# A change to a kernel

A Trainium2 kernel in raw Bass. Each change is traced through the code before it is run; then its result is given, and at the end why.

## The inputs

From the reference program:

~~~python
kernel_name = 'mk_vit_tower_postln_d1_tok_img1024_r4_55f55a'
~~~

The reference program's inputs, by name, type and shape:

~~~text
x: float32 [64, 3, 96, 96]
L0_tok_W: float32 [256, 768]
L0_tok_b: float32 [256]
L0_tok_cls_token: float32 [1, 1, 256]
L0_tok_pos_embed: float32 [1, 37, 256]
L0_attn_gamma: float32 [256]
L0_attn_W_qkv: float32 [256, 1536]
L0_attn_b_qkv: float32 [1536]
L0_attn_W_a: float32 [256, 1024]
L0_attn_b_a: float32 [1024]
L0_attn_W_out: float32 [512, 256]
L0_attn_b_out: float32 [256]
L0_ffn_phi_w: float32 [2048, 256]
L0_ffn_phi_b: float32 [2048]
L0_ffn_expert_w: float32 [64, 256, 256]
L0_ffn_expert_b: float32 [64, 256]
~~~

## The kernel

This version passes the check below. Parts that the changes do not touch are left out, as marked.

~~~python
import concourse.bass as bass
from concourse import mybir
from contextlib import ExitStack
import math
def vit_tower_kernel(nc, x, tok_w, tok_b, cls_token, pos_embed, gamma, w_qkv, b_qkv, w_a, b_a,
                     w_out, b_out, phi_w, phi_b, expert_w, expert_b, out):
    f32, bf16 = mybir.dt.float32, mybir.dt.bfloat16
    ALU, ACT, AX = mybir.AluOpType, mybir.ActivationFunctionType, mybir.AxisListType
    ds = bass.ds
    NP = 128
    BANK = 512
    IMGS, CIN, IMG, _ = x.shape
    D = tok_w.shape[0]
    T = pos_embed.shape[1]
    PATCH = 16
    SIDE = IMG // PATCH
    KD = D // NP
    TOK = IMGS * T
# ... lines 19 to 21 left out
    XP = XB * SIDE
    PH = SIDE // 2
    INNER = w_out.shape[0]
    NC = INNER // NP
    DH = 64
    GI = 3
    GT = GI * T
    NG = -(-IMGS // GI)
    NPT = 6
    PT = 408
    TP = PT * NPT
    assert TP >= NG * GT and NG % 2 == 0
    NS = phi_w.shape[0]
    NE = expert_w.shape[0]
    SL = NS // NE
    SC = NS // NP
    EC = NP // SL
    HS = NS // 2
    HE = NE // 2
    TT = -(-TOK // NP)
    LASTR = TOK - (TT - 1) * NP
    assert TT % 2 == 1 and TP >= TT * NP
    EPS = 1e-5
# ... lines 45 to 47 left out
    with ctx:
        def sem(name):
            return ctx.enter_context(nc.semaphore(name))
        WORDS = 53200
        arena = ctx.enter_context(nc.sbuf_tensor("arena", [NP, WORDS], f32))
        PS = ctx.enter_context(nc.psum_tensor("PS", [NP, 8, BANK], f32))
        class Region:
            def __init__(self, start, end):
                self.at, self.end = start, end
            def take(self, *shape):
                n = math.prod(shape)
                a = arena[:, self.at:self.at + n]
                self.at += n
                assert self.at <= self.end, (self.at, self.end)
                if len(shape) == 1:
                    return a
                names = [f"d{i}" for i in range(len(shape))]
                return a.rearrange(f"p ({' '.join(names)}) -> p {' '.join(names)}",
                                   **{names[i]: shape[i] for i in range(1, len(shape))})
        keep = Region(0, WORDS)
        ident = keep.take(NP)
        ones = keep.take(NP)
        mask = keep.take(GT)
        gam = keep.take(KD)
        neghalf = keep.take(1)
# ... lines 73 to 78 stand in the diff
        qkst = [keep.take(2, GT) for _ in range(AB)]
# ... lines 80 to 85 stand in the diff
        h0T_at = keep.at
        h0T = keep.take(KD, TP)
        outT_at = keep.at
        outT = keep.take(NC, TP)
        xnT_at = keep.at
        xnT = keep.take(KD, TP)
        big_at = keep.at
        ra = Region(big_at, WORDS)
        xnat = [ra.take(CIN, PATCH, IMG) for _ in range(2)]
        patchT = [ra.take(KC, SIDE, XP) for _ in range(2)]
# ... lines 96 to 110 left out
        xst = [rn.take(KD, GT) for _ in range(2)]
        wv = rn.take(KD, INNER)
        raw = h0T
        rb = Region(big_at, WORDS)
        pha = rb.take(3, TP)
        cum = rb.take(2, TP)
        mag = rb.take(2, TP)
        qk = [rb.take(2, TP) for _ in range(2)]
        inv = cum[:, 0]
        rc = Region(big_at, WORDS)
# ... lines 121 to 155 stand in the diff
        d_wc = [sem(f"d_wc{i}") for i in range(2)]
        d_wo, d_phi, d_eb = sem("d_wo"), sem("d_phi"), sem("d_eb")
        d_h0, d_wv = sem("d_h0"), sem("d_wv")
        d_v = [sem(f"d_v{i}") for i in range(2)]
        d_qk = [sem(f"d_qk{i}") for i in range(2)]
        d_grp = [sem(f"d_grp{i}") for i in range(AB)]
# ... lines 162 to 168 stand in the diff
        wt_tr, wt_cp, pos_pre, pos_tr, pos_cp = sem("wt_tr"), sem("wt_cp"), sem("pos_pre"), sem("pos_tr"), sem("pos_cp")
        x_ord = [sem(f"x_ord_{name}") for name in ("act", "dve", "pool")]
        xt_tr, xt_act, xt_dve = sem("xt_tr"), sem("xt_act"), sem("xt_dve")
        pt_mm, h0_cp, h0_cls = sem("pt_mm"), sem("h0_cp"), sem("h0_cls")
        n_sq, n_mm, n_mx, n_ln, n_rs, n_nw, n_xn = (sem(s) for s in ("n_sq", "n_mm", "n_mx", "n_ln", "n_rs", "n_nw", "n_xn"))
        pj_mm, pj_cp = sem("pj_mm"), sem("pj_cp")
        c_chain, c_m2, c_raw, c_lm, c_ex, c_ln, c_t, c_s, c_mx, c_il, c_inv, c_nw, c_qk = (
            sem(s) for s in ("c_chain", "c_m2", "c_raw", "c_lm", "c_ex", "c_ln", "c_t", "c_s", "c_mx", "c_il", "c_inv",
                             "c_nw", "c_qk"))
        sc_step = sem("sc_step")
        a_s, a_scp, a_mk, a_o, a_ocp = (sem(s) for s in ("a_s", "a_scp", "a_mk", "a_o", "a_ocp"))
# ... lines 180 to 198 stand in the diff
        def link(eng, ins, semaphore, value):
            ins.then_inc(semaphore, 1)
            eng.wait_ge(semaphore, value)
        def staggered(eng, n, front, back):
            front(0, 0, 0)
            with eng.Fori(0, (n - 1) // 2) as i:
# ... lines 205 to 228 left out
        def tiles(eng, n, body):
            with eng.Fori(0, n // 2) as i:
                body(2 * i, 0, i)
                body(2 * i + 1, 1, i)
            if n % 2:
                body(n - 1, 0, n // 2)
# ... lines 235 to 245 left out
        def _(sp):
# ... lines 247 to 291 left out
            for c in range(NC):
# ... lines 293 to 301 left out
                def load_group(gi, b, d):
# ... lines 303 to 305 left out
                    sp.dma_start(vst[b][0:GT], v_dram[ds(gi * GT, GT), c * NP:(c + 1) * NP]).then_inc(d_grp[b], 16)
# ... lines 307 to 309 left out
            sp.dma_start(bo, b_out.rearrange("(a n) -> a n", a=1).to_broadcast([NP, D])).then_inc(d_wo, 16)
            sp.wait_ge(a_ocp, 2 + NC * NG)
            def copy_out(t, par, d=None):
                sp.wait_ge(o_mm, t + 1)
                sp.dma_start(ost[par], outT[:, :, ds(t * NP, NP)]).then_inc(d_ost[par], 16)
# ... lines 315 to 363 stand in the diff
            for semaphore, n in CREDITS:
                pool.sem_inc(semaphore, n)
            g.memset(b3f, 0.0).then_inc(s_const, 1)
            g.memset(ident, 0.0).then_inc(s_pool, 1)
            g.memset(mask, float(DH) ** -0.5).then_inc(s_pool, 1)
            pool.wait_ge(s_pool, 2)
            g.affine_select(out=ident, in_=ident, compare_op=ALU.not_equal, fill=1.0, base=0,
                            pattern=[[-1, NP]], channel_multiplier=1).then_inc(s_const, 1)
            g.memset(bias3, 0.0).then_inc(s_const, 1)
            g.memset(ones3, 1.0).then_inc(s_const, 1)
# ... lines 374 to 378 left out
            g.affine_select(out=mask, in_=mask, compare_op=ALU.is_ge, fill=0.0, base=0,
                            pattern=[[1, GT]], channel_multiplier=-1).then_inc(s_pool, 1)
            pool.wait_ge(s_pool, 3)
            m3 = mask.rearrange("p (b t) -> p b t", t=T)
            g.affine_select(out=m3, in_=m3, compare_op=ALU.is_ge, fill=0.0, base=0,
                            pattern=[[-T, GI], [0, T]], channel_multiplier=1).then_inc(s_pool, 1)
# ... lines 385 to 391 left out
            def apply_masks(c):
                base = c * NG
                def apply_mask(gi, b, d):
# ... lines 395 to 398 left out
                    g.tensor_tensor(smk[par][0:GT], sraw[par][0:GT], mask[0:GT].unsqueeze(1).to_broadcast([GT, 2, GT]),
                                    ALU.mult).then_inc(a_mk, 1)
                by_fours(pool, apply_mask, 0, NG)
            for c in range(NC):
                if c:
                    apply_masks(c - 1)
                pool.wait_ge(c_qk, 3 * (c + 1))
                pool.dma_start(qk_dram[c].rearrange("s p n -> p s n"), qk[c % 2]).then_inc(d_qk[c % 2], 16)
            apply_masks(NC - 1)
            pool.wait_ge(a_ocp, 2 + NC * NG)
# ... lines 409 to 459 stand in the diff
            for j in range(3):
                act.wait_ge(wt_tr, j + 1)
                a.activation(tokWT[:, 2 * j:2 * j + 2, :].rearrange("p k e -> p (k e)"), PS[:, j, :], ACT.Copy
                             ).then_inc(wt_cp, 1)
            def patch_copies(q, par, d=None):
                act.wait_ge(pt_mm, 4 * q + 4)
                for u in range(0, 2 * KC, 2):
                    act.wait_ge(xt_tr, q * (2 * KC) + u + 25)
                    a.activation(patchT[par][:, u // 2, 0:PH, :].rearrange("p w r -> p (w r)"),
                                 PS[:, u % 4, 0:PH * XP], ACT.Copy).then_inc(xt_act, 1)
# ... lines 470 to 485 left out
            def project_copies(c):
# ... lines 487 to 495 left out
                with act.Fori(0, NPT) as n:
                    cols = ds(n * PT, PT)
# ... lines 498 to 586 left out
            for j in range(2 * KD * 2):
                act.wait_ge(ph_tr, j + 1)
                k, s = j // 4, j % 4
                a.activation(phiT[:, k, s * BANK:(s + 1) * BANK], PS[:, s, :], ACT.Copy).then_inc(ph_cp, 1)
            def keep_h1(t, par, rows=NP):
                act.wait_ge(o_h, t + 3)
                a.activation(h1[0:rows, ds(t, 1), :], hn[par][0:rows].unsqueeze(1), ACT.Copy).then_inc(o_hc, 1)
                act.wait_ge(o_tr, t + 3)
                a.activation(h1T[:, :, ds(t * NP, rows)],
                             PS[:, 6 + par, 0:D].rearrange("p (k n) -> p k n", k=KD)[:, :, 0:rows], ACT.Copy
                             ).then_inc(o_tc, 1)
            act.wait_ge(s_pad, 1)
            with act.Fori(0, TT // 2) as i:
# ... lines 600 to 634 stand in the diff
            dve.wait_ge(d_pos, 48)
            v.tensor_tensor(pos_nat[0:T], pos_nat[0:T], pos_add[0:T], ALU.add).then_inc(pos_pre, 1)
            dve.wait_ge(d_gam, 16)
            link(dve, v.tensor_scalar(gam, gam, math.sqrt(D), None, ALU.mult), s_setup, 1)
            dve.wait_ge(pos_tr, 1)
            v.tensor_copy(posT.rearrange("p k t -> p (k t)"), PS[:, 3, 0:KD * T]).then_inc(pos_cp, 1)
            dve.wait_ge(pos_cp, 1)
            def patch_copies(q, par, d=None):
# ... lines 643 to 647 left out
                for j in range(4):
                    e, half = j // 2, j % 2
# ... lines 650 to 653 left out
                    add = posT[:, e, 1:T].rearrange("p (s w) -> p s w", s=SIDE)
                    for s in range(SIDE):
                        ins = v.tensor_tensor(dst[:, s, :, half * PH:(half + 1) * PH], src[:, s],
# ... lines 657 to 736 left out
            def out_stats(t, par, d=None):
                dve.wait_ge(o_h, t + 1)
                dve.wait_ge(o_mm, t + 3)
                link(dve, v.tensor_tensor(yst[par], PS[:, 4 + par, 0:D], bo, ALU.add), o_y, t + 3)
                v.bn_stats(bn6[par], yst[par]).then_inc(o_bn, 1)
                wait_apart(dve, o_bn, 2 * t + 1)
                link(dve, v.bn_aggr(stat[par][:, 0:2], bn6[par]), o_bn, 2 * t + 2)
                v.tensor_scalar(stat[par][:, 2:3], stat[par][:, 1:2], EPS, None, ALU.add).then_inc(o_ve, 1)
            def out_norm(t, par, d=None):
                dve.wait_ge(o_rs, t + 1)
                dve.wait_ge(o_hc, t + 1)
                dve.wait_ge(o_tr, t + 1)
# ... lines 749 to 825 stand in the diff
            pe.wait_ge(d_tokw, 16)
            pe.wait_ge(s_const, 9)
            for kc in range(KC):
                for e in range(KD):
                    ins = t_.transpose(PS[:, kc // 2, (kc % 2) * D + e * NP:(kc % 2) * D + (e + 1) * NP],
                                       tokW[:, e, kc * NP:(kc + 1) * NP], ident)
                if kc % 2:
                    ins.then_inc(wt_tr, 1)
            pe.wait_ge(pos_pre, 1)
            for k in range(KD):
                ins = t_.transpose(PS[:, 3, k * T:(k + 1) * T], pos_nat[0:T, k * NP:(k + 1) * NP], ident[0:T, 0:T])
# ... lines 837 to 839 left out
            def patches(q, par, d):
                for done in x_ord:
                    pe.wait_ge(done, 2 * q + 2)
                for u in range(2 * KC):
                    kc, half = u // 2, u % 2
                    pe.wait_ge(xt_act if u % 2 == 0 else xt_dve, 6 * q + u // 2 + 1)
                    for w in range(PH):
                        ins = t_.transpose(PS[:, u % 4, w * XP:(w + 1) * XP], xord[par][0:XP, kc, half * PH + w],
# ... lines 848 to 851 left out
                for j in range(4):
                    e, half = j // 2, j % 2
                    pe.wait_ge(h0_cp, 4 * q + j + 1)
                    for kc in range(KC):
                        ins = t_.matmul(PS[:, 4 + j, 0:PH * XP], tokWT[:, kc, e * NP:(e + 1) * NP],
# ... lines 857 to 923 left out
            for k in range(KD):
                for s in range(4):
                    if k:
                        pe.wait_ge(ph_cp, s + 1)
                    for b in range(4):
                        ins = t_.transpose(PS[:, s, b * NP:(b + 1) * NP], phi_nat[:, 4 * s + b, k * NP:(k + 1) * NP], ident)
                    ins.then_inc(ph_tr, 1)
            pe.wait_ge(d_wo, 32)
            def out_product(t, par, d):
# ... lines 933 to 935 left out
                for k in range(KD):
                    t_.matmul(PS[:, 4 + par, k * NP:(k + 1) * NP], hst[par][:, k], ident, start=k == 0, stop=False,
                              skip_group_check=True)
                for c in range(NC):
                    ins = t_.matmul(PS[:, 4 + par, 0:D], ost[par][:, c], wo[:, c], start=False, stop=c == NC - 1,
                                    skip_group_check=True)
                ins.then_inc(o_mm, 1)
            def out_transpose(t, par, d=None):
                pe.wait_ge(o_h, t + 3)
                pe.wait_ge(o_tc, t + 1)
                for k in range(KD):
                    ins = t_.transpose(PS[:, 6 + par, k * NP:(k + 1) * NP], hn[par][:, k * NP:(k + 1) * NP], ident)
                ins.then_inc(o_tr, 1)
            out_product(0, 0, 0)
            out_product(1, 1, 0)
            with pe.Fori(0, TT // 2 - 1) as i:
                out_product(2 * i + 2, 0, i + 1)
                out_transpose(2 * i, 0)
                out_product(2 * i + 3, 1, i + 1)
                out_transpose(2 * i + 1, 1)
            out_product(TT - 1, 0, TT // 2)
# ... lines 957 to 1059 stand in the diff
def kernel(**inputs):
    import numpy as _np
    import concourse.bacc as _bacc
    from concourse import mybir as _mybir
    from concourse.bass_utils import run_bass_kernel_spmd as _run
    nc = _bacc.Bacc("TRN2", target_bir_lowering=False, num_devices=1)
# ... lines 1066 to 1075 left out
~~~

## The check

Each version is built for the chip and then run in the instruction-level simulator with its race detector on. The run must end, and the outputs must be finite and agree with the reference within bounds. A version can fail by a data race, a semaphore race, a deadlock, NaN or inf, wrong values, a read of memory that it has not written, or a refusal by the build. The simulator fills memory that was never written with NaN and refuses most reads of bytes that still belong to an earlier tile. The race detector takes semaphore waits and drains, with what follows from them, as order. Queue order serves between TensorE's matmuls and transposes, except in the row-tile case below; on another engine it does not order a compute instruction's write after an earlier compute instruction's read, whatever the distance. It also counts as data races, when nothing orders them, two engines on one PSUM bank and 32-partition quadrant, reads included; two matmuls from different row tiles of one tiling mode into one bank and quadrant; and two Pool instructions in which different Q7 cores both read or both write the same 16 partitions, the cores being counted from each operand's start partition. A wait on an engine's compute instruction covers its earlier compute instructions. Most reads of SBUF or PSUM bytes last written under another tensor's name are refused, padding included.

## Change 1, to the kernel above

~~~diff
--- before.py
+++ after.py
@@ -73,6 +73,7 @@
         bias3 = keep.take((NS + INNER) // 2).bitcast(bf16)
         ones3 = keep.take(NP // 2).bitcast(bf16)
         zeros3 = keep.take(NP // 2).bitcast(bf16)
+        attn_at = keep.at
         wc = [keep.take(KD, 4, NP) for _ in range(2)]
         bc = [keep.take(5) for _ in range(2)]
         AB = 4
@@ -80,6 +81,7 @@
         vst = [keep.take(NP) for _ in range(AB)]
         sraw = [keep.take(2, GT) for _ in range(2)]
         smk = [keep.take(2, GT) for _ in range(2)]
+        attn_end = keep.at
         stat = [keep.take(4) for _ in range(2)]
         bn6 = [keep.take(6) for _ in range(2)]
         terms = keep.take(2, 2, IMGS)
@@ -121,35 +123,44 @@
         phiT = rc.take(KD, NS)
         phi_nat = rc.take(SC, D)
         xs = phi_nat
+        lgs_at = rc.at
         wo = rc.take(NC, D)
+        ost = [rc.take(NC, NP) for _ in range(2)]
+        lgs_end = rc.at
         bo = rc.take(D)
         h1 = rc.take(TT, D)
         h1T = rc.take(KD, TP)
-        ost = [rc.take(NC, NP) for _ in range(2)]
         hst = [rc.take(KD, NP) for _ in range(2)]
         yst = [rc.take(D) for _ in range(2)]
         hn = [rc.take(D) for _ in range(2)]
-        chunk_sel = rc.take(NP)
-        smx = rc.take(NE)
+        smx = rc.take(HE)
         ssum = [rc.take(HE) for _ in range(2)]
         est = rc.take(SC, 5)
         ebn = rc.take(SC, 6)
         xtT = [rc.take(KD, NP) for _ in range(2)]
+        mxn = rc.take(2, TT, SL)
+        cmx = rc.take(TT, SL)
+        dn_b = rc.take(HS)
+        rl = Region(lgs_at, lgs_end)
+        lgs = [rl.take(HS) for _ in range(2)]
         rd = Region(xnT_at, big_at)
-        dl = [rd.take(HS) for _ in range(2)]
-        dn = [rd.take(HS) for _ in range(2)]
-        yt = Region(xnT_at, big_at).take(SC, D)
+        dl = [rd.take(HS) for _ in range(3)]
+        dn = [rd.take(HS), dn_b]
+        re_ = Region(attn_at, attn_end)
+        ebb = re_.take(SC, D)
         rf = Region(h0T_at, xnT_at)
         WEB = 5
         we = [rf.take(KD, EC, D) for _ in range(WEB)]
-        eb = rf.take(SC, D)
+        yt = rf.take(SC, D)
         rg = Region(h0T_at, xnT_at)
-        cl = [rg.take(NS) for _ in range(2)]
         cn = [rg.take(NS) for _ in range(2)]
         ct = [rg.take(SC, NP) for _ in range(2)]
+        rh = Region(xnT_at, big_at)
+        lc = [rh.take(NS) for _ in range(2)] + [Region(attn_at, attn_end).take(NS)]
         h0_dram = nc.dram_tensor("h0_scratch", (KD, NP, TP), f32, kind="Internal").ap()
         v_dram = nc.dram_tensor("v_scratch", (NG * GT, INNER), f32, kind="Internal").ap()
         qk_dram = nc.dram_tensor("qk_scratch", (NC, 2, NP, TP), f32, kind="Internal").ap()
+        lg_dram = nc.dram_tensor("lg_scratch", (TT, 2, NP, HS), f32, kind="Internal").ap()
         waited = sem("waited")
         d_tokw, d_pos, d_gam, d_b3 = sem("d_tokw"), sem("d_pos"), sem("d_gam"), sem("d_b3")
         d_x = [sem(f"d_x{i}") for i in range(2)]
@@ -162,7 +173,6 @@
         v_st, v_mm, v_cp = sem("v_st"), sem("v_mm"), sem("v_cp")
         c_sq, c_ph = sem("c_sq"), sem("c_ph")
         d_ost = [sem(f"d_ost{i}") for i in range(2)]
-        d_hst = [sem(f"d_hst{i}") for i in range(2)]
         d_we = [sem(f"d_we{i}") for i in range(WEB)]
         d_st = [sem(f"d_st{i}") for i in range(2)]
         s_const, s_pool, s_act, s_setup, s_pad = sem("s_const"), sem("s_pool"), sem("s_act"), sem("s_setup"), sem("s_pad")
@@ -180,19 +190,29 @@
         ph_tr, ph_cp = sem("ph_tr"), sem("ph_cp")
         o_mm, o_y, o_bn, o_ve, o_rs, o_h, o_hc, o_tr, o_tc = (
             sem(s) for s in ("o_mm", "o_y", "o_bn", "o_ve", "o_rs", "o_h", "o_hc", "o_tr", "o_tc"))
-        m_lg, m_max, m_sub, m_exp, m_sum, m_rc, m_dn, m_x, x_cp = (
-            sem(s) for s in ("m_lg", "m_max", "m_sub", "m_exp", "m_sum", "m_rc", "m_dn", "m_x", "x_cp"))
+        m_lg, m_cp, m_max, m_sub, m_exp, m_sum, m_rc, m_dn, m_x, x_cp = (
+            sem(s) for s in ("m_lg", "m_cp", "m_max", "m_sub", "m_exp", "m_sum", "m_rc", "m_dn", "m_x", "x_cp"))
+        d_lgs = [sem(f"d_lgs{i}") for i in range(2)]
         e_bn, e_ve, e_rs, e_nb, e_th, e_tr, e_tc, e_mm, e_cp = (
             sem(s) for s in ("e_bn", "e_ve", "e_rs", "e_nb", "e_th", "e_tr", "e_tc", "e_mm", "e_cp"))
-        f_lg, f_max, f_sub, f_exp, f_sum, f_rc, f_cn, f_tr, f_tc, f_y, f_yb, f_bn, f_ve, f_rs, f_o = (
-            sem(s) for s in ("f_lg", "f_max", "f_sub", "f_exp", "f_sum", "f_rc", "f_cn", "f_tr", "f_tc", "f_y", "f_yb",
+        d_lc = [sem(f"d_lc{i}") for i in range(3)]
+        f_cm, f_sub, f_exp, f_sum, f_rc, f_cn, f_tr, f_tc, f_y, f_yb, f_bn, f_ve, f_rs, f_o = (
+            sem(s) for s in ("f_cm", "f_sub", "f_exp", "f_sum", "f_rc", "f_cn", "f_tr", "f_tc", "f_y", "f_yb",
                              "f_bn", "f_ve", "f_rs", "f_o"))
         CREDITS = [(xt_tr, 24), (xt_act, 2), (xt_dve, 2), (pt_mm, 8), (h0_cp, 4), (n_mm, 2), (n_mx, 2), (pj_cp, 4),
                    (v_mm, 2), (v_cp, 2), (d_v[0], 16), (d_v[1], 16), (a_scp, 1), (a_mk, 2), (a_o, AB), (a_ocp, 2),
-                   (o_mm, 2), (o_y, 2), (o_h, 2), (o_hc, 2), (o_tr, 2), (o_tc, 2),
-                   (m_lg, 2), (m_sub, 2), (m_dn, 2), (m_x, 2), (e_tc, 2), (e_mm, 2), (e_cp, 2),
-                   (f_lg, 2), (f_sub, 1), (f_cn, 4), (f_tr, 8), (f_tc, 2), (f_y, 2), (f_yb, 2),
-                   (d_st[0], 16), (d_st[1], 16)]
+                   (o_mm, 2), (o_y, 2), (o_h, 2), (o_hc, 2), (o_tr, 2), (o_tc, 2)]
+        HALF_TILES = 2 * TT
+        HC = SC // 2
+        EXPERT_TILE = [TT + 2 + 2 * j for j in range(HC)]
+        assert EXPERT_TILE[-1] < HALF_TILES
+        def need(eng, semaphore, value):
+            if value > 0:
+                eng.wait_ge(semaphore, value)
+        def logit_pair(n):
+            return n % 2 if n < TT else 0
+        def logit_prior(n):
+            return n - 2 if n < TT else n - 1
         def wait_apart(eng, semaphore, value):
             eng.wait_ge(semaphore, value)
             eng.sem_inc(waited, 1)
@@ -315,49 +335,53 @@
                 sp.dma_start(hst[par], h0_dram.rearrange("k p n -> p k n")[:, :, ds(t * NP, NP)]).then_inc(d_ost[par], 16)
             tiles(sp, TT, copy_out)
             sp.wait_ge(o_mm, 2 + TT)
-            sp.wait_ge(s_pad, 1)
             def load_we(c):
                 for k in range(KD):
                     sp.dma_start(we[c % WEB][:, k],
                                  expert_w[c * EC:(c + 1) * EC, k * NP:(k + 1) * NP, :].rearrange("e p h -> p e h")
                                  ).then_inc(d_we[c % WEB], 16)
+            def store_logits(n):
+                half, t = n // TT, n % TT
+                sp.wait_ge(m_cp, 2 * n + 2)
+                sp.dma_start(lg_dram[t, half], lgs[n % 2]).then_inc(d_lgs[n % 2], 16)
             sp.wait_ge(d_ost[0], 32 * (TT // 2 + 1))
             sp.wait_ge(d_ost[1], 32 * (TT // 2))
-            sp.dma_start(eb[0:EC], expert_b.rearrange("(c e) d -> e c d", e=EC)).then_inc(d_eb, 16)
-            for half in range(2):
-                base = half * TT
-                sp.wait_ge(m_lg, 2 + base)
-                def copy_h1(t, par, d=None):
-                    if half == 0:
-                        wait_apart(sp, o_tc, t + 3)
-                    sp.wait_ge(m_lg, t + base + 1)
-                    sp.dma_start(hst[par], h1T[:, :, ds(t * NP, NP)]).then_inc(d_hst[par], 16)
-                tiles(sp, TT, copy_h1)
-                for c in (range(WEB - 2), range(WEB - 2, WEB))[half]:
-                    load_we(c)
-            for c in range(WEB, SC):
-                sp.wait_ge(e_mm, 2 + c - WEB + 1)
+            for c in range(WEB):
                 load_we(c)
-            sp.wait_ge(m_lg, 2 + 2 * TT)
-            def copy_f(t, par, d=None):
-                sp.wait_ge(f_lg, t + 1)
-                sp.dma_start(hst[par], h1T[:, :, ds(t * NP, NP)]).then_inc(d_hst[par], 16)
-            def store(t, par, rows=NP):
+            for e in range(EC):
+                sp.dma_start(ebb[e * SL:(e + 1) * SL], expert_b.rearrange("(c e) d -> e c d", e=EC)[e:e + 1]
+                             .to_broadcast([SL, SC, D])).then_inc(d_eb, 16)
+            for n in range(HALF_TILES):
+                store_logits(n)
+                if n - 1 in EXPERT_TILE:
+                    j = EXPERT_TILE.index(n - 1)
+                    sp.wait_ge(e_mm, j + 1)
+                    load_we(j + WEB)
+            def load_lc(t):
+                need(sp, f_cn, 2 * (t - 2))
+                sp.dma_start(lc[t % 3].rearrange("p (h n) -> p h n", h=2), lg_dram[t].rearrange("h p n -> p h n")
+                             ).then_inc(d_lc[t % 3], 16)
+            def store(t):
+                rows = LASTR if t == TT - 1 else NP
                 sp.wait_ge(f_o, t + 1)
-                sp.dma_start(out[ds(t * NP, rows), :], hn[par][0:rows]).then_inc(d_st[par], 16)
-            copy_f(0, 0)
-            copy_f(1, 1)
-            with sp.Fori(0, TT // 2 - 1) as i:
-                copy_f(2 * i + 2, 0)
-                store(2 * i, 0)
-                copy_f(2 * i + 3, 1)
-                store(2 * i + 1, 1)
-            copy_f(TT - 1, 0)
-            store(TT - 3, 0)
-            store(TT - 2, 1)
-            store(TT - 1, 0, LASTR)
-            sp.wait_ge(d_st[0], 16 + 16 * (TT // 2 + 1))
-            sp.wait_ge(d_st[1], 16 + 16 * (TT // 2))
+                sp.dma_start(out[t * NP:t * NP + rows, :], hn[t % 2][0:rows]).then_inc(d_st[t % 2], 16)
+            sp.wait_ge(m_dn, HALF_TILES)
+            sp.wait_ge(m_x, HALF_TILES)
+            sp.wait_ge(d_lgs[0], 16 * TT)
+            sp.wait_ge(d_lgs[1], 16 * TT)
+            load_lc(0)
+            load_lc(1)
+            for c in range(HC + WEB, SC):
+                sp.wait_ge(e_mm, c - WEB + 1)
+                load_we(c)
+            sp.wait_ge(e_cp, SC)
+            load_lc(2)
+            for t in range(TT):
+                if t + 3 < TT:
+                    load_lc(t + 3)
+                store(t)
+            sp.wait_ge(d_st[0], 16 * (TT // 2 + 1))
+            sp.wait_ge(d_st[1], 16 * (TT // 2))
         @block.gpsimd
         def _(pool):
             g = nc.gpsimd
@@ -409,51 +433,47 @@
             g.memset(h1[LASTR:NP, TT - 1], 0.0).then_inc(s_pool, 1)
             pool.wait_ge(s_pool, 5)
             g.memset(h1T[:, :, TOK:TP], 0.0).then_inc(s_pool, 1)
-            g.memset(chunk_sel, 1.0).then_inc(s_pool, 1)
-            pool.wait_ge(s_pool, 7)
-            sel3 = chunk_sel.rearrange("p (e s) -> p e s", s=SL)
-            g.affine_select(out=sel3, in_=sel3, compare_op=ALU.is_equal, fill=0.0, base=0,
-                            pattern=[[-1, EC], [0, SL]], channel_multiplier=1).then_inc(s_pool, 1)
-            pool.wait_ge(s_pool, 8)
+            pool.wait_ge(s_pool, 6)
             pool.sem_inc(s_pad, 1)
             def out_rstd(t, par, d=None):
                 pool.wait_ge(o_ve, t + 1)
                 g.tensor_tensor(stat[par][:, 3:4], stat[par][:, 2:3], neghalf, ALU.pow).then_inc(o_rs, 1)
             tiles(pool, TT, out_rstd)
-            for half in range(2):
-                base = half * TT
-                pool.wait_ge(m_x, 2 + base)
-                def normalise(t, par, d=None):
-                    n = t + base
-                    pool.wait_ge(m_rc, n + 1)
-                    pool.wait_ge(m_x, n + 1)
-                    g.tensor_tensor(dn[par].rearrange("p (n s) -> p n s", s=SL),
-                                    dl[par].rearrange("p (n s) -> p n s", s=SL),
-                                    ssum[par].unsqueeze(2).to_broadcast([NP, HE, SL]),
-                                    ALU.mult).then_inc(m_dn, 1)
-                tiles(pool, TT, normalise)
-            pool.wait_ge(e_ve, 1)
-            g.tensor_tensor(est[:, :, 3], est[:, :, 2], neghalf.to_broadcast([NP, SC]), ALU.pow).then_inc(e_rs, 1)
-            pool.wait_ge(e_mm, 2 + SC)
-            def combine_norm(t, par, d=None):
+            def normalise(n):
+                pool.wait_ge(m_rc, n + 1)
+                need(pool, m_x, n - 1)
+                g.tensor_tensor(dn[n % 2].rearrange("p (n s) -> p n s", s=SL),
+                                dl[n % 3].rearrange("p (n s) -> p n s", s=SL),
+                                ssum[n % 2].unsqueeze(2).to_broadcast([NP, HE, SL]),
+                                ALU.mult).then_inc(m_dn, 1)
+            def expert_rstd(half):
+                part = slice(half * HC, (half + 1) * HC)
+                pool.wait_ge(e_ve, half + 1)
+                g.tensor_tensor(est[:, part, 3], est[:, part, 2], neghalf.to_broadcast([NP, HC]), ALU.pow).then_inc(e_rs, 1)
+            for n in range(HALF_TILES):
+                normalise(n)
+                if n == TT:
+                    expert_rstd(0)
+            expert_rstd(1)
+            pool.wait_ge(e_mm, SC)
+            def combine_norm(t):
                 pool.wait_ge(f_rc, t + 1)
-                pool.wait_ge(f_tr, 4 * t + 4)
+                need(pool, f_tr, 4 * (t - 1))
                 for h in range(2):
                     part = slice(h * HS, (h + 1) * HS)
-                    g.tensor_tensor(cn[par][:, part].rearrange("p (n s) -> p n s", s=SL),
-                                    cl[par][:, part].rearrange("p (n s) -> p n s", s=SL),
-                                    ssum[par].unsqueeze(1).to_broadcast([NP, HE, SL]),
+                    g.tensor_tensor(cn[t % 2][:, part].rearrange("p (n s) -> p n s", s=SL),
+                                    lc[t % 3][:, part].rearrange("p (n s) -> p n s", s=SL),
+                                    ssum[t % 2].unsqueeze(1).to_broadcast([NP, HE, SL]),
                                     ALU.mult).then_inc(f_cn, 1)
-            def combine_rstd(t, par, d=None):
+            def combine_rstd(t):
                 pool.wait_ge(f_ve, t + 1)
-                g.tensor_tensor(stat[par][:, 3:4], stat[par][:, 2:3], neghalf, ALU.pow).then_inc(f_rs, 1)
-            combine_norm(0, 0)
-            with pool.Fori(0, TT // 2) as i:
-                combine_rstd(2 * i, 0)
-                combine_norm(2 * i + 1, 1)
-                combine_rstd(2 * i + 1, 1)
-                combine_norm(2 * i + 2, 0)
-            combine_rstd(TT - 1, 0)
+                g.tensor_tensor(stat[t % 2][:, 3:4], stat[t % 2][:, 2:3], neghalf, ALU.pow).then_inc(f_rs, 1)
+            combine_norm(0)
+            combine_norm(1)
+            for t in range(TT):
+                if t + 2 < TT:
+                    combine_norm(t + 2)
+                combine_rstd(t)
         @block.scalar
         def _(act):
             a = nc.scalar
@@ -600,35 +620,49 @@
                 keep_h1(2 * i, 0)
                 keep_h1(2 * i + 1, 1)
             keep_h1(TT - 1, 0, LASTR)
-            for half in range(2):
-                def dispatch_exp(t, par, d=None):
-                    act.wait_ge(m_sub, t + half * TT + 3)
-                    a.activation(dl[par], dl[par], ACT.Exp).then_inc(m_exp, 1)
-                tiles(act, TT, dispatch_exp)
-            act.wait_ge(e_nb, 1)
-            for j in range(SC):
+            def dispatch(n):
+                need(act, d_lgs[n % 2], 16 * (n // 2))
+                for s in range(2):
+                    act.wait_ge(m_lg, 2 * n + s + 1)
+                    a.activation(lgs[n % 2][:, s * BANK:(s + 1) * BANK], PS[:, 2 * logit_pair(n) + s, :], ACT.Copy
+                                 ).then_inc(m_cp, 1)
+                act.wait_ge(m_sub, n + 1)
+                a.activation(dl[n % 3], dl[n % 3], ACT.Exp).then_inc(m_exp, 1)
+            def expert_tanh(j):
+                act.wait_ge(e_nb, j // HC + 1)
                 a.activation(xs[:, j], xs[:, j], ACT.Tanh, bias=est[:, j, 4:5], scale=est[:, j, 3:4]).then_inc(e_th, 1)
-            for j in range(SC):
+            def expert_copy(j, bank, at):
                 act.wait_ge(e_tr, j + 1)
-                act.wait_ge(e_mm, j + 1)
-                a.activation(xtT[j % 2], PS[:, j % 2, 0:D].rearrange("p (k n) -> p k n", k=KD), ACT.Copy).then_inc(e_tc, 1)
-            def combine_exp(t, par, d=None):
-                act.wait_ge(f_sub, t + 2)
-                a.activation(cl[par], cl[par], ACT.Exp).then_inc(f_exp, 1)
-            def combine_copies(t, par, d=None):
-                act.wait_ge(f_y, t + 1)
+                need(act, e_mm, j - 1)
+                a.activation(xtT[j % 2], PS[:, bank, at:at + D].rearrange("p (k n) -> p k n", k=KD), ACT.Copy).then_inc(e_tc, 1)
+            for n in range(HALF_TILES):
+                dispatch(n)
+                if n == TT:
+                    for j in range(HC):
+                        expert_tanh(j)
+                if n in EXPERT_TILE:
+                    expert_copy(EXPERT_TILE.index(n), 2, 0)
+            for j in range(HC, SC):
+                expert_tanh(j)
+            for j in range(HC, SC):
+                expert_copy(j, j % 2, 0)
+            def combine_exp(t):
+                act.wait_ge(f_sub, t + 1)
+                a.activation(lc[t % 3], lc[t % 3], ACT.Exp).then_inc(f_exp, 1)
+            def combine_copies(t):
+                need(act, f_y, t - 1)
                 for b in range(4):
-                    act.wait_ge(f_tr, 4 * t + b + 9)
-                    a.activation(ct[par][:, 4 * b:4 * b + 4, :],
-                                 PS[:, 4 + b % 2, :].rearrange("p (j n) -> p j n", n=NP), ACT.Copy).then_inc(f_tc, 1)
-            act.wait_ge(e_mm, 2 + SC)
-            combine_exp(0, 0)
-            with act.Fori(0, TT // 2) as i:
-                combine_copies(2 * i, 0)
-                combine_exp(2 * i + 1, 1)
-                combine_copies(2 * i + 1, 1)
-                combine_exp(2 * i + 2, 0)
-            combine_copies(TT - 1, 0)
+                    g = 4 * t + b
+                    act.wait_ge(f_tr, g + 1)
+                    a.activation(ct[t % 2][:, 4 * b:4 * b + 4, :],
+                                 PS[:, g % 6, :].rearrange("p (j n) -> p j n", n=NP), ACT.Copy).then_inc(f_tc, 1)
+            act.wait_ge(e_mm, SC)
+            combine_exp(0)
+            combine_exp(1)
+            for t in range(TT):
+                if t + 2 < TT:
+                    combine_exp(t + 2)
+                combine_copies(t)
         @block.vector
         def _(dve):
             v = nc.vector
@@ -749,77 +783,97 @@
                 v.tensor_scalar(hn[par], yst[par], stat[par][:, 0:1], stat[par][:, 3:4], ALU.subtract, ALU.mult
                                 ).then_inc(o_h, 1)
             staggered(dve, TT, out_stats, out_norm)
-            for half in range(2):
-                base = half * TT
-                dve.wait_ge(m_dn, 2 + base)
-                def dispatch(t, par, d=None):
-                    n = t + base
-                    lg = PS[:, 2 * par:2 * par + 2, :].rearrange("p b f -> p (b f)").rearrange("p (n s) -> p n s", s=SL)
-                    ex = dl[par].rearrange("p (n s) -> p n s", s=SL)
-                    dve.wait_ge(m_lg, n + 3)
-                    link(dve, v.tensor_reduce(smx[:, 0:HE], lg, AX.X, ALU.max), m_max, n + 1)
-                    dve.wait_ge(m_dn, n + 1)
-                    v.tensor_tensor(ex, lg, smx[:, 0:HE].unsqueeze(2).to_broadcast([NP, HE, SL]), ALU.subtract
-                                    ).then_inc(m_sub, 1)
-                    dve.wait_ge(m_exp, n + 1)
-                    link(dve, v.tensor_reduce(ssum[par], ex, AX.X, ALU.add), m_sum, n + 1)
-                    v.reciprocal(ssum[par], ssum[par]).then_inc(m_rc, 1)
-                tiles(dve, TT, dispatch)
+            def dispatch(n):
+                half, t = n // TT, n % TT
+                bank = 2 * logit_pair(n)
+                lg = PS[:, bank:bank + 2, :].rearrange("p b f -> p (b f)").rearrange("p (n s) -> p n s", s=SL)
+                ex = dl[n % 3].rearrange("p (n s) -> p n s", s=SL)
+                part = HE // 2
+                for s in range(2):
+                    dve.wait_ge(m_cp, 2 * n + s + 1)
+                    v.tensor_reduce(smx[:, s * part:(s + 1) * part], lg[:, s * part:(s + 1) * part], AX.X, ALU.max
+                                    ).then_inc(m_max, 1)
+                dve.wait_ge(m_max, 2 * n + 2)
+                need(dve, m_dn, n - 2)
+                v.tensor_reduce(mxn[:, half, t], lg.rearrange("p n s -> p s n"), AX.X, ALU.max).then_inc(f_cm, 1)
+                v.tensor_tensor(ex, lg, smx.unsqueeze(2).to_broadcast([NP, HE, SL]), ALU.subtract).then_inc(m_sub, 1)
+                dve.wait_ge(m_exp, n + 1)
+                need(dve, m_dn, n - 1)
+                link(dve, v.tensor_reduce(ssum[n % 2], ex, AX.X, ALU.add), m_sum, n + 1)
+                v.reciprocal(ssum[n % 2], ssum[n % 2]).then_inc(m_rc, 1)
+            def take_slots(half):
+                dve.wait_ge(m_x, (half + 1) * TT)
                 for b in range(4):
-                    dve.wait_ge(m_x, 2 + base + TT)
-                    v.tensor_scalar(xs[:, (half * 4 + b) * 2:(half * 4 + b) * 2 + 2].rearrange("p j d -> p (j d)"),
-                                    PS[:, 4 + b, :], -33000.0, 65000.0, ALU.max, ALU.min).then_inc(x_cp, 1)
-            dve.wait_ge(x_cp, 8)
-            for j in range(SC):
-                v.bn_stats(ebn[:, j], xs[:, j]).then_inc(e_bn, 1)
-            dve.wait_ge(e_bn, SC)
-            for j in range(SC):
-                v.bn_aggr(est[:, j, 0:2], ebn[:, j]).then_inc(e_bn, 1)
-            dve.wait_ge(e_bn, 2 * SC)
-            v.tensor_scalar(est[:, :, 2], est[:, :, 1], EPS, None, ALU.add).then_inc(e_ve, 1)
-            dve.wait_ge(e_rs, 1)
-            v.scalar_tensor_tensor(est[:, :, 4], est[:, :, 0], -1.0, est[:, :, 3], ALU.mult, ALU.mult).then_inc(e_nb, 1)
-            for j in range(SC):
-                dve.wait_ge(e_mm, j + 3)
-                v.tensor_copy(yt[:, j], PS[:, 2 + j % 2, 0:D]).then_inc(e_cp, 1)
-            def combine_front(t, par, d=None):
-                lg = PS[:, 0:4, :].rearrange("p b f -> p (b f)").rearrange("p (n s) -> p n s", s=SL)
-                dve.wait_ge(f_lg, t + 3)
-                link(dve, v.tensor_reduce(smx[:, 0:SL], lg.rearrange("p n s -> p s n"), AX.X, ALU.max), f_max, t + 1)
-                dve.wait_ge(f_cn, 2 * t + 2)
-                v.tensor_tensor(cl[par].rearrange("p (n s) -> p n s", s=SL), lg,
-                                smx[:, 0:SL].unsqueeze(1).to_broadcast([NP, NE, SL]), ALU.subtract).then_inc(f_sub, 1)
-            def combine_sum(t, par, d=None):
+                    j = half * HC + 2 * b
+                    v.tensor_scalar(xs[:, j:j + 2].rearrange("p j d -> p (j d)"), PS[:, 4 + b, :],
+                                    -33000.0, 65000.0, ALU.max, ALU.min).then_inc(x_cp, 1)
+            def slot_stats(half):
+                base = 2 * HC * half
+                dve.wait_ge(x_cp, 4 * (half + 1))
+                for j in range(half * HC, (half + 1) * HC):
+                    v.bn_stats(ebn[:, j], xs[:, j]).then_inc(e_bn, 1)
+                dve.wait_ge(e_bn, base + HC)
+                for j in range(half * HC, (half + 1) * HC):
+                    v.bn_aggr(est[:, j, 0:2], ebn[:, j]).then_inc(e_bn, 1)
+                dve.wait_ge(e_bn, base + 2 * HC)
+                part = slice(half * HC, (half + 1) * HC)
+                v.tensor_scalar(est[:, part, 2], est[:, part, 1], EPS, None, ALU.add).then_inc(e_ve, 1)
+                dve.wait_ge(e_rs, half + 1)
+                v.scalar_tensor_tensor(est[:, part, 4], est[:, part, 0], -1.0, est[:, part, 3], ALU.mult, ALU.mult
+                                       ).then_inc(e_nb, 1)
+            def expert_out(j, bank):
+                dve.wait_ge(d_eb, 16 * EC)
+                dve.wait_ge(e_mm, j + 1)
+                v.tensor_tensor(yt[:, j], PS[:, bank, 0:D], ebb[:, j], ALU.add).then_inc(e_cp, 1)
+            for n in range(HALF_TILES):
+                dispatch(n)
+                if n == TT - 1:
+                    take_slots(0)
+                if n == TT:
+                    slot_stats(0)
+                if n - 1 in EXPERT_TILE:
+                    expert_out(EXPERT_TILE.index(n - 1), 3)
+            if HALF_TILES - 1 in EXPERT_TILE:
+                expert_out(HC - 1, 3)
+            take_slots(1)
+            slot_stats(1)
+            dve.wait_ge(f_cm, HALF_TILES)
+            link(dve, v.tensor_tensor(cmx, mxn[:, 0], mxn[:, 1], ALU.max), f_cm, HALF_TILES + 1)
+            for j in range(HC, SC):
+                expert_out(j, 2 + j % 2)
+            def combine_front(t):
+                ex = lc[t % 3].rearrange("p (n s) -> p n s", s=SL)
+                dve.wait_ge(d_lc[t % 3], 16 * (t // 3 + 1))
+                v.tensor_tensor(ex, ex, cmx[:, t].unsqueeze(1).to_broadcast([NP, NE, SL]), ALU.subtract).then_inc(f_sub, 1)
+            def combine_sum(t):
                 dve.wait_ge(f_exp, t + 1)
-                link(dve, v.tensor_reduce(ssum[par], cl[par].rearrange("p (n s) -> p s n", s=SL), AX.X, ALU.add),
+                need(dve, f_cn, 2 * (t - 1))
+                link(dve, v.tensor_reduce(ssum[t % 2], lc[t % 3].rearrange("p (n s) -> p s n", s=SL), AX.X, ALU.add),
                      f_sum, t + 1)
-                v.reciprocal(ssum[par], ssum[par]).then_inc(f_rc, 1)
-            def combine_stats(t, par, d=None):
-                dve.wait_ge(f_y, t + 3)
-                link(dve, v.tensor_tensor(yst[par].unsqueeze(1), PS[:, 6 + par:7 + par, 0:D], h1[:, ds(t, 1), :], ALU.add),
-                     f_yb, t + 3)
-                v.bn_stats(bn6[par], yst[par]).then_inc(f_bn, 1)
-                wait_apart(dve, f_bn, 2 * t + 1)
+                v.reciprocal(ssum[t % 2], ssum[t % 2]).then_inc(f_rc, 1)
+            def combine_stats(t):
+                par = t % 2
+                dve.wait_ge(f_y, t + 1)
+                link(dve, v.tensor_tensor(yst[par], PS[:, 6 + par, 0:D], h1[:, t], ALU.add), f_yb, t + 1)
+                link(dve, v.bn_stats(bn6[par], yst[par]), f_bn, 2 * t + 1)
                 link(dve, v.bn_aggr(stat[par][:, 0:2], bn6[par]), f_bn, 2 * t + 2)
                 v.tensor_scalar(stat[par][:, 2:3], stat[par][:, 1:2], EPS, None, ALU.add).then_inc(f_ve, 1)
-            def combine_out(t, par, d):
+            def combine_out(t):
+                par = t % 2
                 dve.wait_ge(f_rs, t + 1)
-                dve.wait_ge(d_st[par], 16 * d + 16)
+                need(dve, d_st[par], 16 * (t // 2))
                 v.tensor_scalar(hn[par], yst[par], stat[par][:, 0:1], stat[par][:, 3:4], ALU.subtract, ALU.mult
                                 ).then_inc(f_o, 1)
-            combine_front(0, 0)
-            combine_sum(0, 0)
-            with dve.Fori(0, TT // 2) as i:
-                combine_front(2 * i + 1, 1)
-                combine_stats(2 * i, 0)
-                combine_sum(2 * i + 1, 1)
-                combine_out(2 * i, 0, i)
-                combine_front(2 * i + 2, 0)
-                combine_stats(2 * i + 1, 1)
-                combine_sum(2 * i + 2, 0)
-                combine_out(2 * i + 1, 1, i)
-            combine_stats(TT - 1, 0)
-            combine_out(TT - 1, 0, TT // 2)
+            for t in range(3):
+                combine_front(t)
+                combine_sum(t)
+            for t in range(TT):
+                if t + 3 < TT:
+                    combine_front(t + 3)
+                combine_stats(t)
+                if t + 3 < TT:
+                    combine_sum(t + 3)
+                combine_out(t)
         @block.tensor
         def _(pe):
             t_ = nc.tensor
@@ -957,103 +1011,95 @@
             out_transpose(TT - 3, 0)
             out_transpose(TT - 2, 1)
             out_transpose(TT - 1, 0)
-            def logits(bank, col, n_banks, par):
-                for s in range(n_banks):
-                    cols = slice(col + s * BANK, col + (s + 1) * BANK)
-                    t_.matmul(PS[:, bank + s, :], ones3[0:65], bias3[0:65, cols], start=True, stop=False)
+            def logits(n):
+                half, t = n // TT, n % TT
+                need(pe, m_sub, logit_prior(n) + 1)
+                for s in range(2):
+                    bank = PS[:, 2 * logit_pair(n) + s, :]
+                    cols = slice(half * HS + s * BANK, half * HS + (s + 1) * BANK)
+                    t_.matmul(bank, ones3[0:65], bias3[0:65, cols], start=True, stop=False)
                     for k in range(KD):
-                        ins = t_.matmul(PS[:, bank + s, :], hst[par][:, k], phiT[:, k, cols], start=False, stop=k == KD - 1)
-                return ins
+                        ins = t_.matmul(bank, h1T[:, k, t * NP:(t + 1) * NP], phiT[:, k, cols], start=False, stop=k == KD - 1)
+                    ins.then_inc(m_lg, 1)
+            def accumulate(n):
+                half, t = n // TT, n % TT
+                pe.wait_ge(m_dn, n + 1)
+                if t == 0:
+                    need(pe, x_cp, 4 * half)
+                    for b in range(4):
+                        t_.matmul(PS[:, 4 + b, :], zeros3[0:1], bias3[0:1, 0:BANK], start=True, stop=False)
+                for j in range(HC):
+                    ins = t_.matmul(PS[:, 4 + j // 2, (j % 2) * D:(j % 2 + 1) * D], dn[n % 2][:, j * NP:(j + 1) * NP],
+                                    h1[:, t, :], start=False, stop=False, skip_group_check=True)
+                if t == TT - 1:
+                    for b in range(4):
+                        ins = t_.matmul(PS[:, 4 + b, :], zeros3[0:1], bias3[0:1, 0:BANK], start=False, stop=True)
+                ins.then_inc(m_x, 1)
+            def transpose_slots(j, bank):
+                pe.wait_ge(e_th, j + 1)
+                need(pe, e_tc, j - 1)
+                for k in range(KD):
+                    ins = t_.transpose(PS[:, bank, k * NP:(k + 1) * NP], xs[:, j, k * NP:(k + 1) * NP], ident)
+                ins.then_inc(e_tr, 1)
+            def experts(j, bank):
+                pe.wait_ge(e_tc, j + 1)
+                pe.wait_ge(d_we[j % WEB], 32 * (j // WEB + 1))
+                need(pe, e_cp, j - 1)
+                for k in range(KD):
+                    for e in range(EC):
+                        rows = slice(e * SL, (e + 1) * SL)
+                        ins = t_.matmul(PS[rows, bank, 0:D], xtT[j % 2][:, k, rows], we[j % WEB][:, k, e], start=k == 0,
+                                        stop=k == KD - 1, skip_group_check=True)
+                ins.then_inc(e_mm, 1)
             pe.wait_ge(ph_cp, 8)
             pe.wait_ge(o_y, 2 + TT)
             pe.wait_ge(o_tc, 2 + TT)
-            for half in range(2):
-                base = half * TT
-                if half:
-                    pe.wait_ge(x_cp, 4)
-                pe.wait_ge(m_sub, 2 + base)
+            logits(0)
+            logits(1)
+            for n in range(HALF_TILES):
+                if n + 2 < HALF_TILES:
+                    logits(n + 2)
+                accumulate(n)
+                if n in EXPERT_TILE:
+                    transpose_slots(EXPERT_TILE.index(n), 2)
+                if n - 1 in EXPERT_TILE:
+                    j = EXPERT_TILE.index(n - 1)
+                    if j:
+                        pe.wait_ge(e_cp, j)
+                    experts(j, 3)
+            if HALF_TILES - 1 in EXPERT_TILE:
+                pe.wait_ge(e_cp, HC - 1)
+                experts(HC - 1, 3)
+            transpose_slots(HC, HC % 2)
+            for j in range(HC, SC):
+                if j + 1 < SC:
+                    transpose_slots(j + 1, (j + 1) % 2)
+                experts(j, 2 + j % 2)
+            pe.wait_ge(e_cp, SC)
+            def turn(t, b):
+                g = 4 * t + b
+                pe.wait_ge(f_cn, 2 * t + 1 + b // 2)
+                need(pe, f_tc, g - 5)
+                for j in range(4):
+                    s = 4 * b + j
+                    ins = t_.transpose(PS[:, g % 6, j * NP:(j + 1) * NP], cn[t % 2][:, s * NP:(s + 1) * NP], ident)
+                ins.then_inc(f_tr, 1)
+            def add(t, b):
+                if b == 0:
+                    need(pe, f_yb, t - 1)
+                pe.wait_ge(f_tc, 4 * t + b + 1)
+                for j in range(4):
+                    s = 4 * b + j
+                    ins = t_.matmul(PS[:, 6 + t % 2, 0:D], ct[t % 2][:, s], yt[:, s], start=s == 0, stop=s == SC - 1)
+                if b == 3:
+                    ins.then_inc(f_y, 1)
+            for b in range(4):
+                turn(0, b)
+            for t in range(TT):
                 for b in range(4):
-                    t_.matmul(PS[:, 4 + b, :], zeros3[0:1], bias3[0:1, 0:BANK], start=True, stop=False)
-                def dispatch_logits(t, par, d):
-                    n = t + base
-                    pe.wait_ge(d_hst[par], 16 * (half * ((TT + 1) // 2 if par == 0 else TT // 2) + d + 1))
-                    pe.wait_ge(m_sub, n + 1)
-                    logits(2 * par, half * HS, 2, par).then_inc(m_lg, 1)
-                def accumulate(t, par, last=False):
-                    pe.wait_ge(m_dn, t + base + 3)
-                    for j in range(SC // 2):
-                        ins = t_.matmul(PS[:, 4 + j // 2, (j % 2) * D:(j % 2 + 1) * D], dn[par][:, j * NP:(j + 1) * NP],
-                                        h1[:, t, :] if last else h1[:, ds(t, 1), :], start=False, stop=False,
-                                        skip_group_check=True)
-                    if last:
-                        for b in range(4):
-                            ins = t_.matmul(PS[:, 4 + b, :], zeros3[0:1], bias3[0:1, 0:BANK], start=False, stop=True)
-                    ins.then_inc(m_x, 1)
-                dispatch_logits(0, 0, 0)
-                with pe.Fori(0, TT // 2) as i:
-                    dispatch_logits(2 * i + 1, 1, i)
-                    accumulate(2 * i, 0)
-                    dispatch_logits(2 * i + 2, 0, i + 1)
-                    accumulate(2 * i + 1, 1)
-                accumulate(TT - 1, 0, last=True)
-            pe.wait_ge(d_eb, 16)
-            def transpose_slots(j):
-                pe.wait_ge(e_th, j + 1)
-                pe.wait_ge(e_tc, j + 1)
-                for k in range(KD):
-                    ins = t_.transpose(PS[:, j % 2, k * NP:(k + 1) * NP], xs[:, j, k * NP:(k + 1) * NP], ident)
-                ins.then_inc(e_tr, 1)
-            transpose_slots(0)
-            for j in range(SC):
-                if j + 1 < SC:
-                    transpose_slots(j + 1)
-                pe.wait_ge(e_tc, j + 3)
-                pe.wait_ge(d_we[j % WEB], 32 * (j // WEB + 1))
-                pe.wait_ge(e_cp, j + 1)
-                bank = PS[:, 2 + j % 2, 0:D]
-                for e in range(EC):
-                    rows = slice(e * SL, (e + 1) * SL)
-                    for k in range(KD):
-                        t_.matmul(bank[rows], xtT[j % 2][:, k, rows], we[j % WEB][:, k, e], start=k == 0, stop=False,
-                                  skip_group_check=True)
-                t_.matmul(bank, chunk_sel[0:EC], eb[0:EC, j], start=False, stop=True, skip_group_check=True).then_inc(e_mm, 1)
-            pe.wait_ge(e_cp, 2 + SC)
-            hb = [2 * ((TT + 1) // 2), 2 * (TT // 2)]
-            def combine_logits(t, par, d):
-                pe.wait_ge(d_hst[par], 16 * (d + (hb[par] + 1)))
-                pe.wait_ge(f_sub, t + 1)
-                logits(0, 0, 4, par).then_inc(f_lg, 1)
-            def combine(t, par, d=None):
-                pe.wait_ge(f_cn, 2 * t + 6)
-                def turn(b):
-                    pe.wait_ge(f_tc, 4 * t + b + 1)
-                    for j in range(4):
-                        s = 4 * b + j
-                        ins = t_.transpose(PS[:, 4 + b % 2, j * NP:(j + 1) * NP], cn[par][:, s * NP:(s + 1) * NP], ident)
-                    ins.then_inc(f_tr, 1)
-                def add(b):
-                    if b == 0:
-                        pe.wait_ge(f_yb, t + 1)
-                    pe.wait_ge(f_tc, 4 * t + b + 3)
-                    for j in range(4):
-                        s = 4 * b + j
-                        ins = t_.matmul(PS[:, 6 + par, 0:D], ct[par][:, s], yt[:, s], start=s == 0, stop=s == SC - 1)
-                    return ins
-                turn(0)
-                turn(1)
-                add(0)
-                turn(2)
-                add(1)
-                turn(3)
-                add(2)
-                add(3).then_inc(f_y, 1)
-            combine_logits(0, 0, 0)
-            with pe.Fori(0, TT // 2) as i:
-                combine_logits(2 * i + 1, 1, i)
-                combine(2 * i, 0)
-                combine_logits(2 * i + 2, 0, i + 1)
-                combine(2 * i + 1, 1)
-            combine(TT - 1, 0)
+                    if t + 1 < TT:
+                        turn(t + 1, b)
+                    add(t, b)
 _INS = ['x', 'L0_tok_W', 'L0_tok_b', 'L0_tok_cls_token', 'L0_tok_pos_embed', 'L0_attn_gamma', 'L0_attn_W_qkv',
         'L0_attn_b_qkv', 'L0_attn_W_a', 'L0_attn_b_a', 'L0_attn_W_out', 'L0_attn_b_out', 'L0_ffn_phi_w',
         'L0_ffn_phi_b', 'L0_ffn_expert_w', 'L0_ffn_expert_b']
~~~

### Trace

1. Hunks in order.
 - Region marks `attn_at`, `attn_end` around wc, bc, qkst, vst, sraw, smk.
 - `rc`: ost moved beside wo, both aliased by `lgs`; chunk_sel removed; smx shrunk to HE; mxn, cmx, dn_b added. dl becomes 3 deep, `ebb` and lc[2] lie in the attention area, yt moves to `rf`, lc[0..1] to xnT; `lg_dram` added.
 - Semaphores: d_hst, f_lg, f_max dropped; m_cp, d_lgs, d_lc, f_cm added. CREDITS loses all m_*, e_*, f_*, d_st entries. Helpers need, logit_pair, logit_prior, EXPERT_TILE added.
 - SP: bias broadcast, store_logits, load_lc, stores unrolled.
 - Pool: s_pool waits, normalise, expert_rstd, combine.
 - ACT: logit copies into lgs, exp, tanh, expert copies.
 - DVE: dispatch, take_slots, slot_stats, expert_out, combine.
 - PE: logits(n), accumulate(n), experts interleaved, combine.

2. Sizes. `j // 4` over `2 * KD * 2` trips with s = j % 4, and `PS[:, 4 + j // 2, (j % 2) * D:...]`, agree with D=256, KD=2, NS=2048, SC=16, HS=1024, HC=8. TP=2448 with T=37 and IMGS=64 gives GT=111, NG=22, TT=19, LASTR=64; these satisfy both asserts. Below, TT stays symbolic where the result depends on it.

3. Space. With SL=32 and EC=4, `rf` holds 5*2048+4096=14336 words against 14688 (if NC=4). `rd` holds 4096 of 4896. ebb needs 4096 of 2048+10+888+512+444+444=4346. lgs needs 2048; wo plus ost give 1024+1024. `rc` totals 25424 words against 53200-25984=27216. No overflow appears.

4. Does the third lc buffer destroy ebb? Both begin at attn_at. `load_lc(2)` follows `sp.wait_ge(e_cp, SC)`, and e_cp comes from the ebb read. Closed. lc[0] and lc[1] cover dl and dn[0]; `sp.wait_ge(m_dn, HALF_TILES)` and `sp.wait_ge(m_x, HALF_TILES)` cover their last readers. Reload t needs f_cn 2*(t-2), exactly the count after tile t-3.

5. First dispatch trips. PE issues logits(0) into banks 0,1 and logits(1) into banks 2,3; both needs are ≤0. m_lg rises by two per tile. ACT waits `2 * n + s + 1`, copies to lgs, and increments m_cp. DVE waits the same m_cp value per bank, so ACT and DVE do not meet in a bank. DVE then raises m_sub to 1; ACT exp, DVE reciprocal, Pool normalise give m_dn=1; accumulate(0) gives m_x=1. Reuse: dl[n%3] waits m_dn n-2, ssum waits m_dn n-1, dn waits m_x n-1; each count equals the old reader's completion. smx is overwritten only after m_exp of the previous tile, which follows its m_sub.

6. First write to lgs over wo and ost: ACT waits m_lg, which PE raises after all output products, and PE waited on the ost DMAs. h1T padding: Pool's `g.memset(h1T[:, :, TOK:TP], 0.0)` precedes s_pad, ACT waits s_pad before keep_h1, PE waits `o_tc, 2 + TT`. Closed.

7. Middle trip, PE at n=16: logits(18) uses pair 0 and needs m_sub 17 (prior 16), supplied by dispatch(16). That needs logits(16), issued at n=14. accumulate(16) follows. At n=17: logits(19) has pair 0 and prior 18, so it needs m_sub 19. dispatch(18) needs logits(18), already issued, and m_dn 16 from normalise(15), which needs m_x 14, already given. m_sub reaches 19 and logits(19) goes ahead, then accumulate(17), m_x=18.

8. Trip n=18 (TT-1). The PE order is `if n + 2 < HALF_TILES: logits(n + 2)` and then `accumulate(n)`. logits(20) begins with `need(pe, m_sub, logit_prior(n) + 1)`; logit_prior(20)=19, so PE waits for m_sub 20. Single buffering has shortened the distance from two tiles to one. Who gives the twentieth m_sub? DVE's dispatch(19).

9. Can DVE reach dispatch(19)? Its loop runs `dispatch(n)` and then `if n == TT - 1: take_slots(0)`. After dispatch(18) it enters take_slots(0), whose first line is `dve.wait_ge(m_x, (half + 1) * TT)`, that is m_x ≥ 19. The nineteenth m_x is raised by accumulate(18). PE issues that only after logits(20), where it is blocked on m_sub 20.

10. Could a credit fill either count? The new CREDITS ends at `(o_tc, 2)`; m_x and m_sub are absent. m_x is raised once per accumulate (`ins.then_inc(m_x, 1)`), m_sub once per dispatch. At the stall m_x=18 and m_sub=19. No other printed increment exists. Could TT matter? logits(TT+1) has prior TT and needs m_sub TT+1 from dispatch(TT), behind take_slots(0), which needs m_x TT from accumulate(TT-1), behind logits(TT+1). The cycle holds for any such TT. Each engine takes its waits in stream order; the PE reordering that the Trainium skill describes under "TensorE: Matmul & The Clock Gate" pulls only LDWEIGHTS ahead, with matmuls in program order, so accumulate(18) cannot pass the blocked logits.

11. Remaining places, briefly. d_lgs: store n follows m_cp 2n+2, whose ACT copy waited for the earlier DMA on that slot, so two DMAs do not share an outstanding count. `hn` and d_st use t//2 completed stores, correct without credits. The combine turn waits f_tc g-5, right for six banks. The last two lie beyond the stall.

12. Weighing. No space, legality or early race fault was found up to the stall. The cycle PE logits(TT+1) → m_sub TT+1 → DVE take_slots(0) → m_x TT → PE accumulate(TT-1) is certain on every schedule and stands mid-dispatch, before any output. The forecast is a deadlock.

Verdict before the run: it deadlocks (chance of passing: 2 in 100).

### Result

The version deadlocked.

~~~text
DeadlockException: Deadlock detected!
simulate(): machine quiescent with 55 timeline(s) still parked — deadlock:
  core 0 I-1086: parked on SemWait { wait: SyncWait { sync_type: semaphore, id: 200, ant_name: Some("m_rc"), wait_mode: sem_ge_imm, wait_value: Some(20), wait_reg: None }, receive_overhead_ns: 8 }
  core 0 I-2582: parked on SemWait { wait: SyncWait { sync_type: semaphore, id: 197, ant_name: Some("m_sub"), wait_mode: sem_ge_imm, wait_value: Some(20), wait_reg: None }, receive_overhead_ns: 8 }
  core 0 I-4291: parked on SemWait { wait: SyncWait { sync_type: semaphore, id: 202, ant_name: Some("m_x"), wait_mode: sem_ge_imm, wait_value: Some(19), wait_reg: None }, receive_overhead_ns: 7 }
[cut]
~~~

## Trying a fix

Steps 8 to 10 name this cycle: I-2582 is PE's `logits(20)` on `m_sub` 20, I-4291 DVE's `take_slots(0)` on `m_x` 19, I-1086 Pool's `normalise(19)` on `m_rc` 20. PE must finish tile n before `logits(n + 2)`, in the expert tiles too.

~~~diff
--- before.py
+++ after.py
@@ -1058,6 +1058,4 @@
             logits(1)
             for n in range(HALF_TILES):
-                if n + 2 < HALF_TILES:
-                    logits(n + 2)
                 accumulate(n)
                 if n in EXPERT_TILE:
@@ -1068,4 +1066,6 @@
                         pe.wait_ge(e_cp, j)
                     experts(j, 3)
+                if n + 2 < HALF_TILES:
+                    logits(n + 2)
             if HALF_TILES - 1 in EXPERT_TILE:
                 pe.wait_ge(e_cp, HC - 1)
~~~

`accumulate(18)` now gives `m_x` 19 before `logits(20)` waits. Moving only `take_slots(0)` would leave two cycles: `e_tr` 1 behind `logits(23)`, and `e_mm` 1 behind `logits(24)`; the new order opens both. Tile n then needs only logits already issued. Counts, bank waits and space stay unchanged. The remaining risk is a race or value fault in the expert or combine code, which the stalled run never reached. Chance of passing: 77 in 100.

The patched version passed the check.

The run confirms the new order; no run tried the two further cycles, and the patched version was not run on a chip. It cures the fault. For "I-2582 is PE's": that line prints no engine, and ACT's `dispatch(19)` parks on the same count. "PE must" is too strong: by the code, later slot and expert calls on DVE and ACT would also serve. Up to n = 17 the failing version could issue `logits(n + 2)` before `accumulate(n)`; now only `logits(n + 1)` goes ahead of it. Using the new order only from n = 18 on would keep the old overlap (not run).

## Why change 1 failed

The rule that decides the case is that waits are met in stream order, so a step between two tiles must not wait for work queued behind a prefetch that itself needs that engine's next tile. It comes from the code. Matmuls in program order come from the Trainium skill's tensor engine page. The old kernel finished both loops of a half before reading the slots, with no logits of the next half ahead. A chip would hang too.

The trace in hindsight. The forecast was right. Step 9 decided it, with step 8's order and step 10's stall counts. Step 6 rested on left-out lines for "PE waited on the ost DMAs". Step 3's 25984 words of base follow from the printed allocations and the inferred sizes. The `m_x` wait confirms TT = 19. Step 11 passed over the expert interleave, where two further cycles stand in the failing version (not run); the patched version has neither.

To carry over. When double-buffered PSUM tiles become single-buffered partway through a pipelined loop, recount how far each engine may run ahead there. Check that no engine's step between two tiles, one-off or repeated, waits for work queued behind a prefetch that needs that engine's next tile.
